# Conditioned mixture-of-experts feed-forward layer with top-2 routing of tokens

A Trainium2 kernel in raw Bass, and a series of changes to it. Each change is traced through the code, then its result is given.

The kernel projects the tokens, picks two of eight experts for each, and sorts the token slots into 39 tiles of 128 rows. The first eight tiles belong to experts 0 to 7 in order, and the expert of each later tile is read from `te` into registers. For each tile the Pool queue gathers rows, the tensor engine runs both expert layers on them, itself transposing those of the first seven tiles, the scalar engine applies Gelu, the vector engine forms the output rows, and an accumulating scatter adds them to `out`. Weights are split into high and low fp16 halves in `wsp`, partly over memory that routing used earlier. Every engine has its own instruction stream, and explicit semaphores order what the engines share of SBUF and of the eight PSUM banks.

## The inputs

The reference program's inputs, by name, type and shape:

~~~text
x: float32 [2, 1024, 256]
cond_1024: float32 [2, 256]
L0_cond_weight: float32 [256, 256]
L0_ffn_router_w: float32 [8, 256]
L0_ffn_router_b: float32 [8]
L0_ffn_lang_w: float32 [4, 256]
L0_ffn_lang_b: float32 [4]
L0_ffn_w1: float32 [8, 256, 1024]
L0_ffn_b1: float32 [8, 1024]
L0_ffn_w2: float32 [8, 1024, 256]
L0_ffn_b2: float32 [8, 256]
~~~

## The kernel

This version passes the check below. Parts that the changes do not touch are left out, as marked.

~~~python
from contextlib import ExitStack
import concourse.bass as bass
from concourse import mybir
F32, F16 = mybir.dt.float32, mybir.dt.float16
F8 = mybir.dt.float8e4
BF16 = mybir.dt.bfloat16
I16, I32, U32 = mybir.dt.int16, mybir.dt.int32, mybir.dt.uint32
ALU, ACT, AX = mybir.AluOpType, mybir.ActivationFunctionType, mybir.AxisListType
ON_PE, ON_DVE = mybir.EngineType.PE, mybir.EngineType.DVE
RED = bass.bass_isa.ReduceOp
P = 128
NB, SEQ, D = 2, 1024, 256
E, L, F = 8, 4, 1024
NR = E + L
N = NB * SEQ
T = N // P
TB = T // NB
K = 2
NT = N * K // P + E - 1
WIDE = range(E, NT)
KD, KF = D // P, F // P
GH = KF // 2
ROW = D + E
ROW16 = 2 * ROW
EPS = 1e-8
HALF = KD * F
SLOTS = 4
RING = 3
OUTS = 5
ROWS = 5
WARM = 10
AHEAD = 2
DIRECT = 3
PLACE = (0, 4, 3, 8, 2, 3, 7, 9, 6, 5, 2, 1, 0, 5, 1, 2)
SPLIT_ORDER = (0, 2, 4, 6, 9, 8, 3, 7, 11, 1, 10, 12, 13, 14, 15, 5)
HIGHS = {0: (0, 2, 4, 6, 9), 1: (8, 3), 2: (7,), 3: (11,), 5: (1, 10), 7: (12,), 9: (13,), 11: (14,), 13: (15,), 15: (5,)}
LOWS = {1: (4,), 2: (6, 9, 8, 3), 3: (7,), 4: (11,), 5: (1, 10), 7: (12,), 9: (13,), 11: (14,), 13: (15,), 15: (5,)}
GROUPS = ((0, 2, 4), (6, 8, 11), (1, 9), (3, 7), (10, 12), (5, 13), (14, 15))
GRAM_BANKS = (7, 5, 6, 7, 5, 7, 5)
EARLY_GROUPS = 3
GRAMS = {4: 4, 7: 5, 9: 6}
XACT = 5
TURNED = 7
CURS = 5
BANKS_Y = 5
WIDTH_Y = D + NR
XCHUNKS = (0, 2, 4, 8, 12, 16)
BATCH = 8
NH = 2 * RING
BIG = 1e30
MAGIC = 1.5 * float(1 << 23)
FIELD_SCALE = 268 - 64
FIELD_GELU = 27
FIELD_MAX = 254
ULP = float(1 << 23)
ROUND = 1.5 * ULP
FIELD_H = 389 - 127
FIELD_HB = 267
FIELD_O = 113 + 64
C_GELU, C_H, C_O, C_P, NCUR = KF, KF + 1, KF + 2, KF + 3, KF + 4
def adaln_moe(nc, x, cond, cw, rw, rb, lw, lb, w1, b1, w2, b2, out):
    y_rows = nc.dram_tensor("y_rows", (N + P, ROW), F32, kind="Internal").ap()
# ... lines 63 to 67 left out
    with ctx:
        def sb(name, shape, dt=F32):
            return ctx.enter_context(nc.sbuf_tensor(name, shape, dt))
        def sem(name):
            return ctx.enter_context(nc.semaphore(name))
# ... lines 73 to 83 left out
        def carve(n):
            at[0] += n
            assert at[0] <= 2 * HALF
            return scratch[:, at[0] - n:at[0]]
        W = carve(KD * D).rearrange("p (k d) -> p k d", k=KD)
        WT = carve(KD * D).rearrange("p (o i) -> p o i", o=KD)
# ... lines 90 to 115 left out
        RL = rows[0:NR, 1, 0:D]
        biasr = sb("biasr", [P, NR])
        R = sb("R", [P, KD, NR])
# ... lines 119 to 154 left out
        def share(*shape):
            n = 1
            for q in shape:
                n *= q
            route_at[0] += n
            assert route_at[0] <= 2 * HALF - (P + NT) * K * T // 2
            flat = work[:, route_at[0] - n:route_at[0]]
            return flat.rearrange("p (t e) -> p t e", t=shape[0]) if len(shape) == 2 else flat.rearrange(
                "p (k t e) -> p k t e", k=shape[0], t=shape[1])
        lg, lpp, le = share(T, NR), share(T, L + 1), share(T, L)
        tiles_i = share(NT - E, E)[0:1].bitcast(I32)
        padv = share(1, NT)[:, 0, :]
        eq, r2, oh = share(T, E), share(T, E), share(K, T, E)
        pex = payv[:, :, D:ROW]
        own = share(K, T, E)
        cmp = own[0:1].rearrange("p k t e -> p (k t e)")[:, 0:(NT - E) * E].rearrange("p (n e) -> p n e", e=E)
        h32 = pay[:, 0:2 * GH * P].rearrange("p (g n) -> p g n", g=2)
        hsp = pay[:, 2 * GH * P:2 * GH * P + NH * GH * P].bitcast(F16).rearrange(
            "p (h s c n) -> p h s c n", h=NH, s=2, c=GH)
        hraw = pay[:, 2 * GH * P:2 * GH * P + NH * GH * P].rearrange("p (h c n) -> p h c n", h=NH, c=GH)
        ohv = onehot[:, :].rearrange("p (s c) -> p s c", s=P)
        xwords = onehot[:, 0:RING * 2 * D].bitcast(F32).rearrange("p (r n) -> p r n", r=RING)
        xsp = onehot[:, 0:RING * 2 * D].rearrange("p (r s k n) -> p r s k n", r=RING, s=2, k=KD)
        outb = onehot[:, RING * 2 * D:(RING + OUTS) * 2 * D].bitcast(F32).rearrange("p (r n) -> p r n", r=OUTS)
        ps = ctx.enter_context(nc.psum_tensor("ps", [P, 8, 512], F32))
        HB, OB, XB, MB, SB, LB, RB = 0, 3, 6, 4, 5, 4, 2
        YMAX, YS, BM, BS, WS = 0, 128, 192, 384, 400
        ones_ready = sem("ones_ready"); ident_set = sem("ident_set"); ident_ready = sem("ident_ready")
        warm_ready = sem("warm_ready"); zero_ready = sem("zero_ready")
        consts = sem("consts"); iota_ready = sem("iota_ready"); consts2 = sem("consts2")
        cond_in = sem("cond_in"); cw_in = sem("cw_in"); rl_in = sem("rl_in"); b1_in = sem("b1_in"); bias_in = sem("bias_in")
        x_in = [sem(f"x_in{c}") for c in range(len(XCHUNKS) - 1)]
        w_in = [sem(f"w_in{i}") for i in range(max(PLACE) + 1)]
        b2_in = sem("b2_in"); pads_out = sem("pads_out"); x_copied = sem("x_copied"); y_written = sem("y_written")
        p_written = sem("p_written")
# ... lines 190 to 211 left out
        def parts_of(n):
            e = n // 2
            if n % 2 == 0:
                return [wsp[:, e, s * HALF:(s + 1) * HALF].rearrange("p (c d) -> p c d", d=D) for s in range(2)]
            both = wsp[:, e, 2 * HALF:4 * HALF].rearrange("p (c s d) -> p c s d", c=KF, s=2)
            return [both[:, :, s, :] for s in range(2)]
        def earlier(n):
            return [m for m in range(n) if PLACE[m] == PLACE[n]]
        def staged_flat(n):
            q = PLACE[n]
            if q < 4:
                return stage[:, q, :]
            e = (E - 1, 5, E - 2)[(q - 4) // 2]
            return wsp[:, e, q % 2 * 2 * HALF:(q % 2 + 1) * 2 * HALF].bitcast(F32)
        def staged(n):
            return staged_flat(n).rearrange("p (c d) -> p c d", d=D)
        def wait_split(eng, n):
            eng.wait_ge(w_split, SPLIT_ORDER.index(n) + 1)
        def group_of(n):
            return [n in halves for halves in GROUPS].index(True)
        def column(n):
            return [m for halves in GROUPS for m in halves].index(n)
        def of_group(ap, g):
            n = column(GROUPS[g][0])
            return ap[:, n:n + len(GROUPS[g])]
        def times_turned(j):
            return len([i for i in range(TURNED, j + 1) if i % RING == j % RING])
        def wait_turned(eng, j):
            if j < TURNED:
                eng.wait_ge(t_done, j + 1)
            else:
                eng.wait_ge(turned[j % RING], 16 * times_turned(j))
        def experts_of(engine, j, n):
            _, values = nc.values_load_multi_w_load_instructions(
                te[0:1, bass.ds(j, n)], engines=(engine,), min_val=0, max_val=E - 1,
                skip_runtime_bounds_check_because="te counts experts and is cut off at the last one")
            return values
        def lookup(engine):
            known = {}
            def expert(j):
                if j < E:
                    return j
                if j not in known:
                    n = min(BATCH, NT - j)
                    known.update(zip(range(j, j + n), experts_of(engine, j, n)))
                return known[j]
            return expert
        block = ctx.enter_context(nc.Block())
        @block.sync
        def _(sp):
# ... lines 262 to 265 left out
            sp.dma_start(b1r[:, :], b1.rearrange("e (c p) -> (e c) p", p=P)).then_inc(b1_in, 16)
            sp.dma_start(biasr[:, 0:E], rb.rearrange("(a n) -> a n", a=1).broadcast_to([P, E])).then_inc(bias_in, 16)
            sp.dma_start(biasr[:, E:NR], lb.rearrange("(a n) -> a n", a=1).broadcast_to([P, L])).then_inc(bias_in, 16)
            def load_weights(n):
                for m in earlier(n):
                    wait_split(sp, m)
                src = (w1_v if n % 2 == 0 else w2_v)[n // 2]
                dst = staged(n).rearrange("p (k a) d -> p k (a d)", k=KD if n % 2 == 0 else KF)
                sp.dma_start(dst, src).then_inc(w_in[PLACE[n]], 16)
# ... lines 275 to 292 left out
            sp.dma_start(b2bc[:, :, :].rearrange("p e d -> p (e d)"),
                         b2.rearrange("(a e) d -> a (e d)", a=1).broadcast_to([P, E * D])).then_inc(b2_in, 16)
            for j in range(RING):
                sp.wait_ge(gathered[j], 16)
# ... lines 297 to 311 left out
        def _(pool):
# ... lines 313 to 315 left out
            g.memset(ident[:, :], 0.0).then_inc(ident_set, 1)
            pool.wait_ge(ident_set, 1)
            g.affine_select(out=ident[:, :], in_=ident[:, :], compare_op=ALU.not_equal, fill=1.0, base=0,
                            pattern=[[-1, P]], channel_multiplier=1).then_inc(ident_ready, 1)
            g.memset(tri[:, :], 1.0).then_inc(consts, 1)
            g.memset(ones32[:, :], 1.0).then_inc(consts, 1)
            g.iota(first[:, :], pattern=[[-1, E]], base=E, channel_multiplier=0).then_inc(consts, 1)
            g.iota(eids[:, :], pattern=[[1, E]], base=0, channel_multiplier=0).then_inc(consts, 1)
            g.iota(over_base[:, :], pattern=[[-P, E]], base=(E - 1) * P, channel_multiplier=0).then_inc(consts, 1)
            g.memset(before[:, :, :], float(P)).then_inc(consts, 1)
            g.iota(tok1[:, :], pattern=[[0, K], [SEQ, NB], [1, TB]], base=1, channel_multiplier=TB).then_inc(consts, 1)
            g.iota(padi[:, :], pattern=[[0, 1]], base=N + 1, channel_multiplier=1).then_inc(consts, 1)
            g.iota(tiles_i[:, :, :], pattern=[[P, NT - E], [0, E]], base=0, channel_multiplier=0).then_inc(consts, 1)
            g.iota(te[:, 0:E], pattern=[[1, E]], base=0, channel_multiplier=0).then_inc(consts, 1)
            g.memset(lpp[:, :, L:L + 1], 0.0).then_inc(consts, 1)
            g.memset(rows[:, 0, :], 0.0).then_inc(zero_ready, 1)
            pool.wait_ge(consts, 11)
            g.affine_select(out=tri[:, :], in_=tri[:, :], compare_op=ALU.is_gt, fill=0.0, base=0,
                            pattern=[[1, P]], channel_multiplier=-1).then_inc(consts2, 1)
            g.affine_select(out=before[:, :, :], in_=before[:, :, :], compare_op=ALU.is_gt, fill=0.0, base=0,
                            pattern=[[1, E], [-1, E]], channel_multiplier=0).then_inc(consts2, 1)
            g.tensor_copy(ident16[:, :], ident[:, :]).then_inc(consts2, 1)
            g.tensor_copy(padf[:, :], padi[:, :]).then_inc(consts2, 1)
            g.tensor_copy(tok16[:, :], tok1[:, :]).then_inc(consts2, 1)
            g.tensor_copy(homes[:, :], eids[:, :]).then_inc(consts2, 1)
            g.iota(iota[:, :, :], pattern=[[1, P], [0, K * T]], base=0, channel_multiplier=0).then_inc(iota_ready, 1)
            def over(ap, n):
                return ap.rearrange("p (t a) -> p t a", a=1).broadcast_to([P, T, n])
            pool.wait_ge(best, 1)
            g.tensor_tensor(pex, lg[:, :, 0:E], over(s1[:, 3, :], E), ALU.subtract).then_inc(p_in, 1)
            def scale_early(g_):
                pool.wait_ge(w_raw, g_ + 1)
                g.tensor_scalar(of_group(wround, g_), of_group(wraw, g_).bitcast(I32), 2.0 ** -24, ROUND, ALU.mult,
                                ALU.add).then_inc(w_rounded, 1)
                pool.wait_ge(w_rounded, g_ + 1)
                g.tensor_scalar(of_group(wscale, g_).bitcast(I32), of_group(wround, g_), -ULP,
                                (FIELD_SCALE + 1 + ROUND) * ULP, ALU.mult, ALU.add).then_inc(w_scaled[g_], 1)
                for n in GROUPS[g_]:
                    c = column(n)
                    last = g.tensor_scalar(wt[:, n:n + 1], wround[:, c:c + 1], -(ROUND + 1), 1.0, ALU.add, ALU.mult)
                last.then_inc(w_t[g_], 1)
            scale_early(0)
            pool.wait_ge(second, 1)
            g.tensor_tensor(pe1[:, 0, :], s1[:, 4, :], s1[:, 3, :], ALU.subtract).then_inc(p_in, 1)
            pool.wait_ge(p_exp, 2)
            g.tensor_scalar(pe1[:, 2, :], pe1[:, 1, :], 1.0, None, ALU.add).then_inc(p_sum, 1)
            pool.wait_ge(p_inv, 1)
            g.tensor_tensor(pex, pex, over(pe1[:, 1, :], E), ALU.mult).then_inc(p_ready, 1)
            pool.wait_ge(p_ready, 1)
            for b in range(NB):
                g.dma_start(y_tiles[:, b, :, D:ROW], payv[:, b * TB:(b + 1) * TB, D:ROW]).then_inc(p_written, 16)
            scale_early(1)
            scale_early(2)
            def gather(j):
                g.indirect_dma_start(out=rows[:, j % ROWS, :], out_offset=None, in_=y_rows,
                                     in_offset=bass.IndirectOffsetOnAxis(ap=idx[:, j:j + 1], axis=0)
                                     ).then_inc(gathered[j % ROWS], 16)
            pool.wait_ge(y_written, 16 * 4)
            pool.wait_ge(p_written, 16 * NB)
            pool.wait_ge(pads_out, 32)
            pool.wait_ge(idx_ready, 1)
            def gather_next(j):
                wait_turned(pool, j - ROWS)
                pool.wait_ge(cur_ready, j - ROWS + 1)
                gather(j)
            for j in range(ROWS):
# ... lines 382 to 384 left out
            for j in range(NT):
                if j + ROWS + AHEAD < NT:
                    gather_next(j + ROWS + AHEAD)
                if j < NT - 3:
                    pool.wait_ge(o_read, j + 1)
                    g.tensor_scalar(outb[:, j % OUTS, :], outb[:, j % OUTS, :], cur[:, j % CURS, C_P:NCUR], None,
                                    ALU.mult).then_inc(o_ready, 1)
                    pool.wait_ge(o_ready, j + 1)
                else:
                    pool.wait_ge(o_last, j - NT + 4)
                if j == 0:
                    pool.wait_ge(x_copied, 16 * NB)
                else:
                    pool.wait_ge(added, 16 * j)
                g.indirect_dma_start(out=out, out_offset=bass.IndirectOffsetOnAxis(ap=idx[:, j:j + 1], axis=0),
                                     in_=outb[:, j % OUTS, :], in_offset=None,
                                     compute_op=ALU.add).then_inc(added, 16)
            pool.wait_ge(added, 16 * NT)
        @block.tensor
        def _(pe):
            mm, tr = nc.tensor.matmul, nc.tensor.transpose
            def keep_warm(n, bank, width):
                for _ in range(n):
                    mm(ps[:, bank, 512 - width:512], ones[:, :], ones[:, 0:1].broadcast_to([P, width]), start=True, stop=True)
# ... lines 409 to 429 left out
            def transpose_x(q):
                if 2 * q in XCHUNKS:
                    pe.wait_ge(x_in[XCHUNKS.index(2 * q)], 16)
                if q >= 2:
                    pe.wait_ge(xt_ready, q - 1)
                for t in range(2):
                    for k in range(KD):
                        last = tr(ps[:, 6 + q % 2, (t * KD + k) * P:(t * KD + k + 1) * P],
                                  xin[:, 2 * q + t, k * P:(k + 1) * P], ident[:, :])
                last.then_inc(xt_psum, 1)
# ... lines 440 to 456 left out
            def rows_of_y(t):
                pe.wait_ge(xt_ready, t // 2 + 1)
                if t >= BANKS_Y:
                    pe.wait_ge(lg_read, t - BANKS_Y + 1)
                for k in range(KD):
                    last = mm(ps[:, t % BANKS_Y, 0:WIDTH_Y], xT[:, t, k * P:(k + 1) * P], Wyr[:, t // TB, k, :],
                              start=(k == 0), stop=(k == KD - 1))
                last.then_inc(y_psum, 1)
            def gram(g):
                for h in range(g):
                    if GRAM_BANKS[h] == GRAM_BANKS[g]:
                        if h < EARLY_GROUPS:
                            pe.wait_ge(w_raw, h + 1)
                        else:
                            pe.wait_ge(w_scaled[h], 1)
                if GRAM_BANKS[g] == SB:
                    pe.wait_ge(nfb_ready, 1)
                for i, n in enumerate(GROUPS[g]):
                    pe.wait_ge(w_in[PLACE[n]], 16 * (len(earlier(n)) + 1))
                    half = staged_flat(n).bitcast(BF16).rearrange("p (a two) -> p a two", two=2)
                    for c in range(HALF // P):
                        cols = half[:, c * P:(c + 1) * P, 1]
                        last = mm(ps[:, GRAM_BANKS[g], i * P:(i + 1) * P], cols, cols, start=(c == 0),
                                  stop=(c == HALF // P - 1))
                last.then_inc(gram_done[g], 1)
            def sum_squares(g):
                if g < EARLY_GROUPS:
                    pe.wait_ge(w_sq, sum(len(h) for h in GROUPS[0:g + 1]))
                else:
                    pe.wait_ge(w_max, g - EARLY_GROUPS + 1)
                mm(ps[:, GRAM_BANKS[g], WS:WS + len(GROUPS[g])], ones32[:, :], of_group(wsum, g), start=True,
                   stop=True).then_inc(w_psum[g], 1)
            pe.wait_ge(consts, 11)
            pe.wait_ge(consts2, 6)
            pe.wait_ge(wyr_ready, 1)
            for t in range(T):
                rows_of_y(t)
                if t == 1:
                    pe.wait_ge(b1_in, 16)
                    tr(ps[:, SB, BM:BM + E * KF], b1r[:, :], ident[0:E * KF, 0:E * KF]).then_inc(b1_psum, 1)
                    transpose_x(4)
                if t == 3:
                    transpose_x(5)
                    pe.wait_ge(ym_ready, 1)
                    tr(ps[0:1, SB, YMAX:YMAX + P], ysm[:, :], ident[:, :]).then_inc(ym_psum, 1)
                if t == 4:
                    pe.wait_ge(y_max, 1)
                    mm(ps[:, SB, YS:YS + 1], ones32[0:1, :], ymax[0:1, 1:2], start=True, stop=True).then_inc(ys_psum, 1)
                    transpose_x(6)
                    transpose_x(7)
                    pe.wait_ge(b1_ready, 1)
                    pe.wait_ge(ys_ready, 1)
                    tr(ps[0:E, SB, 256:256 + P], bmx[:, :], ident[:, :]).then_inc(bm_psum, 1)
                if t == 7:
                    pe.wait_ge(b1_max, 1)
# ... lines 512 to 518 left out
            pe.wait_ge(picked, 1)
            mm(ps[:, 3, 0:E], ones[:, :], Mt[:, :], start=True, stop=True).then_inc(counted, 1)
            for h in range(2):
                place = ps[:, RB, h * T * E:(h + 1) * T * E]
                mm(place, tri[:, :], M16[:, :, :].rearrange("p t e -> p (t e)"), start=True, stop=False)
                if h:
                    mm(place.rearrange("p (t e) -> p t e", e=E), ones[:, :],
                       homes[:, :].rearrange("p (a e) -> p a e", a=1).broadcast_to([P, T, E]), start=False, stop=False)
                for t in range(T - 1):
                    last = mm(place[:, (t + 1) * E:T * E].rearrange("p (a e) -> p a e", e=E), ones[:, :],
                              M16[:, t:t + 1, :].broadcast_to([P, T - 1 - t, E]), start=False, stop=(t == T - 2))
            last.then_inc(ranked, 1)
            sum_squares(1)
            gram(2)
            keep_warm(4, 1, 512)
            sum_squares(2)
            pe.wait_ge(tok_hot, 1)
            for q in range(4):
                pe.wait_ge(hot_ready, q + 1)
                for c in range(q * K * T // 4, (q + 1) * K * T // 4):
                    last = mm(ps[:, MB, 0:NT], ohv[:, :, c], tilehot[:, :, c], start=(c == 0), stop=(c == K * T - 1))
            last.then_inc(mapped, 1)
            gram(3)
            keep_warm(WARM, 1, 512)
            expert = lookup(ON_PE)
            def transpose_rows(j):
                pe.wait_ge(gathered[j % ROWS], 16 * (j // ROWS + 1))
                if j:
                    pe.wait_ge(x_split, j)
                row = rows[:, j % ROWS, 0:D].bitcast(F16)
                to = ps[:, XB, 0:D].bitcast(F16)
                for q in range(2 * KD):
                    last = tr(to[:, q * P:(q + 1) * P], row[:, q * P:(q + 1) * P], ident16[:, :])
                last.then_inc(t_done, 1)
            def up_step(j, g, c):
                e = expert(j)
                steps = [(0, 0, 0), (0, 0, 1), (0, 1, 0), (0, 1, 1), (1, 0, 0), (1, 1, 0)]
                for q, (w, k, part) in enumerate(steps):
                    o = w * HALF + k * F + (g * GH + c) * P
                    last = mm(ps[:, HB + (2 * j + g) % RING, c * P:(c + 1) * P],
                              wsp[:, bass.ds(e, 1), o:o + P].rearrange("p a f -> p (a f)"),
                              xsp[:, j % RING, part, k, :], start=(q == 0), stop=(q == len(steps) - 1))
                return last
# ... lines 562 to 577 left out
            def blocks(up, down):
                if up is not None:
                    j, g = up
                    if j < E:
                        wait_split(pe, 2 * j)
                    if j == E:
                        pe.wait_ge(w_split, 1 + max(SPLIT_ORDER.index(n) for n in range(0, 2 * E, 2)))
                    if g == 0 and j < TURNED:
                        pe.wait_ge(x_split, j + 1)
                    elif g == 0:
                        wait_turned(pe, j)
                if down is not None:
                    j, g = down
                    if j < DIRECT:
                        pe.wait_ge(w_in[PLACE[2 * j + 1]], 16 * (len(earlier(2 * j + 1)) + 1))
                        pe.wait_ge(gelu_done, 2 * j + g + 1)
                        if j >= 2 and g == 0:
                            pe.wait_ge(o_read, j - 1)
                    else:
                        if j < E:
                            wait_split(pe, 2 * j + 1)
                        if j == E:
                            pe.wait_ge(w_split, 1 + max(SPLIT_ORDER.index(n) for n in range(1, 2 * E, 2)))
                        pe.wait_ge(h_split, 2 * (j - DIRECT) + g + 1)
                for c in range(GH):
                    if up is not None:
                        up_last = up_step(*up, c)
                    if down is not None:
                        down_last = down_step(*down, c)
                if up is not None:
                    up_last.then_inc(l1_done, 1)
                if down is not None and down[1] == 1:
                    down_last.then_inc(l2_done, 1)
            pe.wait_ge(te_ready, 1)
            expert(E)
            transpose_rows(0)
            blocks((0, 0), None)
            transpose_rows(1)
            blocks((0, 1), None)
            sum_squares(3)
            for j in range(NT):
                if j + 2 < TURNED:
                    transpose_rows(j + 2)
                if NT - 4 < j < NT - 1:
                    blocks(None, (j - 1, 1))
                    blocks((j + 1, 0), None)
                else:
                    blocks((j + 1, 0) if j + 1 < NT else None, (j - 1, 1) if j else None)
                if 2 * j in GRAMS:
                    sum_squares(GRAMS[2 * j])
                if 2 * j + 1 in GRAMS:
                    gram(GRAMS[2 * j + 1])
                blocks((j + 1, 1) if j + 1 < NT else None, (j, 0))
                if 2 * j + 1 in GRAMS:
                    sum_squares(GRAMS[2 * j + 1])
# ... lines 633 to 636 left out
        def _(act):
# ... lines 638 to 647 left out
            def copy_xt(q):
                act.wait_ge(xt_psum, q + 1)
                a.activation(xT[:, 2 * q:2 * q + 2, :], ps[:, 6 + q % 2, :].rearrange("p (t n) -> p t n", t=2),
                             ACT.Copy).then_inc(xt_ready, 1)
# ... lines 652 to 656 left out
            def gram_sums(g):
                act.wait_ge(gram_done[g], 1)
                for i, n in enumerate(GROUPS[g]):
                    k = column(n)
                    if k >= 2:
                        act.wait_ge(w_sq, k - 1)
                    a.activation(gjunk[:, k % 2, :], ps[:, GRAM_BANKS[g], i * P:(i + 1) * P], ACT.Relu,
                                 accum_out=wsum[:, k:k + 1], saturate=False).then_inc(w_sq, 1)
            def copy_sums(g):
                act.wait_ge(w_psum[g], 1)
                a.activation(of_group(wraw, g), ps[:, GRAM_BANKS[g], WS:WS + len(GROUPS[g])], ACT.Copy).then_inc(w_raw, 1)
            def split_high(n):
                if n in (8, 9):
                    act.wait_ge(idx_ready, 1)
                    act.wait_ge(te_ready, 1)
                    act.wait_ge(p_ready, 1)
                if n in (10, 11):
                    wait_split(act, 6)
                    wait_split(act, 8)
                if n in (12, 13):
                    wait_split(act, 3)
                    wait_split(act, 7)
                    act.wait_ge(l2_done, 2)
                if n in (14, 15):
                    wait_split(act, 1)
                    wait_split(act, 9)
                    wait_split(act, 13)
                    act.wait_ge(l2_done, 1)
                act.wait_ge(w_in[PLACE[n]], 16 * (len(earlier(n)) + 1))
                act.wait_ge(w_scaled[group_of(n)], 1)
                a.activation(parts_of(n)[0], staged(n), ACT.Copy,
                             scale=wscale[:, column(n):column(n) + 1]).then_inc(w_high, 1)
# ... lines 689 to 711 left out
            def copy_x(j):
                act.wait_ge(t_done, j + 1)
                a.activation(xwords[:, j % RING, :], ps[:, XB, 0:D], ACT.Copy).then_inc(x_split, 1)
            def high_h(j):
                act.wait_ge(gelu_done, 2 * j + 1)
                a.activation(hsp[:, 2 * j % NH, 0, :, :].rearrange("p c n -> p (c n)"), h32[:, 0, :], ACT.Copy,
                             scale=cur[:, j % CURS, C_H:C_H + 1]).then_inc(h_high0, 1)
            def gelus(j, g):
                if g == 0:
                    act.wait_ge(cur_ready, j + 1)
                act.wait_ge(l1_done, 2 * j + g + 1)
                if j > DIRECT:
                    act.wait_ge(h_split, 2 * (j - 1 - DIRECT) + g + 1)
                for c in range(GH):
                    cc = g * GH + c
                    to = hraw[:, (2 * j + g) % NH, c, :] if j < DIRECT else h32[:, g, c * P:(c + 1) * P]
                    last = a.activation(to, ps[:, HB + (2 * j + g) % RING, c * P:(c + 1) * P], ACT.Gelu,
                                        bias=cur[:, j % CURS, cc:cc + 1], scale=cur[:, j % CURS, C_GELU:C_GELU + 1])
                last.then_inc(gelu_done, 1)
                if j >= DIRECT and g == 0:
                    high_h(j)
            def weigh(j):
                r = j % OUTS
                act.wait_ge(o_read, j + 1)
                a.activation(outb[:, r, :], outb[:, r, :], ACT.Copy, scale=cur[:, j % CURS, C_P:NCUR]).then_inc(o_last, 1)
            copy_x(0)
            copy_x(1)
            gelus(0, 0)
            for j in range(NT):
                gelus(j, 1)
                if j + 2 < XACT:
                    copy_x(j + 2)
                for n in HIGHS.get(2 * j + 1, ()):
                    split_high(n)
                if j == NT - 2:
                    weigh(NT - 3)
                if j + 1 < NT:
                    gelus(j + 1, 0)
                for n in HIGHS.get(2 * j + 2, ()):
                    split_high(n)
            weigh(NT - 2)
            weigh(NT - 1)
        @block.vector
        def _(dve):
            v = nc.vector
            steps = [0]
            def step(ins):
                steps[0] += 1
                ins.then_inc(dve_step, 1)
                dve.wait_ge(dve_step, steps[0])
            def beside(ins):
                steps[0] += 1
                ins.then_inc(dve_step, 1)
# ... lines 765 to 770 left out
            dve.wait_ge(v_psum, 1)
            v.tensor_scalar(dv[:, 0, :], ps[:, RB, 0:KD * NB], EPS, None, ALU.add).then_inc(v_ready, 1)
            dve.wait_ge(v_root, 1)
            step(v.reciprocal(dv[:, 2, :], dv[:, 1, :]))
# ... lines 775 to 786 left out
            def max_of_x(c):
                t0, t1 = XCHUNKS[c], XCHUNKS[c + 1]
                dve.wait_ge(x_in[c], 16)
                v.tensor_reduce(xmax[:, c:c + 1], xin[:, t0:t1, :].rearrange("p t d -> p (t d)"), AX.X, ALU.max,
                                apply_absolute_value=True).then_inc(x_max, 1)
# ... lines 792 to 810 left out
            dve.wait_ge(ym_psum, 1)
            v.tensor_reduce(ymax[0:1, 0:1], ps[0:1, SB, YMAX:YMAX + P], AX.X, ALU.max).then_inc(x_bound, 1)
            dve.wait_ge(x_bound, 1)
            v.scalar_tensor_tensor(out=ymax[0:1, 1:2], in0=ymax[0:1, 0:1], scalar=float(D), in1=ymax[0:1, 0:1],
# ... lines 815 to 821 left out
            def gram_max(g):
                m = len(GROUPS[g])
                dve.wait_ge(gram_done[g], 1)
                v.tensor_reduce(of_group(wsum, g), ps[:, GRAM_BANKS[g], 0:m * P].rearrange("p (h c) -> p h c", h=m),
                                AX.X, ALU.max).then_inc(w_max, 1)
            def scale_weights(g):
                dve.wait_ge(w_psum[g], 1)
                step(v.tensor_scalar(of_group(wround, g), ps[:, GRAM_BANKS[g], WS:WS + len(GROUPS[g])].bitcast(I32), 2.0 ** -24,
                                     ROUND, ALU.mult, ALU.add))
                v.tensor_scalar(of_group(wscale, g).bitcast(I32), of_group(wround, g), -ULP,
                                (FIELD_SCALE + 1 + ROUND) * ULP, ALU.mult, ALU.add).then_inc(w_scaled[g], 1)
                for n in GROUPS[g]:
                    c = column(n)
                    last = v.tensor_scalar(wt[:, n:n + 1], wround[:, c:c + 1], -(ROUND + 1), 1.0, ALU.add, ALU.mult)
                last.then_inc(w_t[g], 1)
            def split_low(n):
                hi, lo = parts_of(n)
                dve.wait_ge(w_high, SPLIT_ORDER.index(n) + 1)
                v.scalar_tensor_tensor(out=lo, in0=staged(n), scalar=wscale[:, column(n):column(n) + 1], in1=hi,
                                       op0=ALU.mult, op1=ALU.subtract).then_inc(w_split, 1)
            def scale_of_b1(t):
                if t == 0:
                    dve.wait_ge(bm_psum, 1)
                    v.tensor_reduce(bm8[:, :], ps[0:E, SB, 256:256 + P], AX.X, ALU.max).then_inc(b1_max, 1)
                if t == 8:
                    dve.wait_ge(bs_psum, 1)
                    step(v.tensor_scalar(bfield[:, :], ps[:, SB, BS:BS + E].bitcast(I32), 23, None,
                                         ALU.logical_shift_right))
                    v.tensor_scalar(nfb[:, :], bfield[:, :], -float(FIELD_HB), -float(FIELD_MAX), ALU.add,
                                    ALU.max).then_inc(nfb_ready, 1)
# ... lines 852 to 859 left out
            def over(ap, n):
                return ap.rearrange("p (t a) -> p t a", a=1).broadcast_to([P, T, n])
            def each(ap):
                return ap.rearrange("p (a e) -> p a e", a=1).broadcast_to([P, T, E])
# ... lines 864 to 877 left out
            def pick(k, logits, m, found):
                v.tensor_reduce(s1[:, m, :], logits, AX.X, ALU.max).then_inc(found, 1)
                dve.wait_ge(found, 1)
                step(v.tensor_tensor(eq[:, :, :], logits, over(s1[:, m, :], E), ALU.is_equal))
                step(v.tensor_tensor(eq[:, :, :], eq[:, :, :], each(first[:, :]), ALU.mult))
                step(v.tensor_reduce(s1[:, 1, :], eq[:, :, :], AX.X, ALU.max))
                step(v.tensor_tensor(oh[:, k, :, :], eq[:, :, :], over(s1[:, 1, :], E), ALU.is_equal))
# ... lines 885 to 900 left out
            dve.wait_ge(ranked, 1)
            step(v.scalar_tensor_tensor(out=eq[:, :, :], in0=ps[:, RB, 0:T * E].rearrange("p (t e) -> p t e", e=E),
                                        scalar=float(P), in1=each(base[:, 1, :]), op0=ALU.is_ge, op1=ALU.mult))
            step(v.tensor_tensor(eq[:, :, :], ps[:, RB, T * E:2 * T * E].rearrange("p (t e) -> p t e", e=E), eq[:, :, :],
                                 ALU.add))
            step(v.tensor_tensor(own[:, :, :, :], oh[:, :, :, :], eq[:, :, :].rearrange(
                "p (a t) e -> p a t e", a=1).broadcast_to([P, K, T, E]), ALU.mult))
            with nc.allow_low_precision(reason="slots are whole numbers below 2^13"):
                step(v.tensor_reduce(slot[:, 0, :], own[:, :, :, :].rearrange("p k t e -> p (k t) e"), AX.X, ALU.add))
            v.tensor_scalar(slot[:, 2, :], slot[:, 0, :], P - 1, None, ALU.bitwise_and)
            step(v.tensor_scalar(slot[:, 1, :], slot[:, 0, :], 7, None, ALU.logical_shift_right))
            def every(q, n):
                return slot[:, q:q + 1, :].broadcast_to([P, n, K * T])
            dve.wait_ge(iota_ready, 1)
            v.tensor_tensor(tilehot[:, :, :], iota[:, 0:NT, :], every(1, NT), ALU.is_equal).then_inc(tile_hot, 1)
            dve.wait_ge(tile_hot, 1)
            v.tensor_tensor(tilehot[:, :, :], tilehot[:, :, :], tok16[:, :].rearrange("p (a c) -> p a c", a=1).broadcast_to(
                [P, NT, K * T]), ALU.mult).then_inc(tok_hot, 1)
            for q in range(4):
                c0, c1 = q * K * T // 4, (q + 1) * K * T // 4
                v.tensor_tensor(ohv[:, :, c0:c1], iota[:, :, c0:c1], slot[:, 2:3, c0:c1].broadcast_to([P, P, c1 - c0]),
                                ALU.is_equal).then_inc(hot_ready, 1)
            step(v.tensor_scalar(ends[0:1, 0, :], tl[0:1, 1, :], -MAGIC, float(P), ALU.add, ALU.mult))
            step(v.tensor_tensor(ends[0:1, 1, :], ends[0:1, 0, :], base[0:1, 0, :], ALU.add))
            dve.wait_ge(mapped, 1)
            step(v.tensor_scalar(padv[:, :], ps[:, MB, 0:NT], 0.0, padf[:, 0:1], ALU.is_equal, ALU.mult))
            v.scalar_tensor_tensor(out=idx[:, :], in0=ps[:, MB, 0:NT], scalar=-1.0, in1=padv[:, :],
                                   op0=ALU.add, op1=ALU.add).then_inc(idx_ready, 1)
            step(v.tensor_tensor(cmp[:, :, :], tiles_i[:, :, :],
                                 ends[0:1, 1:2, :].broadcast_to([1, NT - E, E]), ALU.is_ge))
            step(v.tensor_reduce(tef[:, :], cmp[:, :, :], AX.X, ALU.add))
            v.tensor_scalar(te[:, E:NT], tef[:, :], float(E - 1), None, ALU.min).then_inc(te_ready, 1)
            wt2 = wt[:, :].rearrange("p (e w) -> p e w", w=2)
            def gelu_table(e0, e1):
                for g in sorted({group_of(2 * e) for e in range(e0, e1)}):
                    dve.wait_ge(w_t[g], 1)
                v.tensor_scalar(tab[:, e0:e1, C_GELU].bitcast(I32), wt2[:, e0:e1, 0], yg[:, 0:1], ULP, ALU.add,
                                ALU.mult).then_inc(tab_ready, 1)
# ... lines 939 to 953 left out
            def copy_x(j):
                dve.wait_ge(t_done, j + 1)
                v.tensor_copy(xwords[:, j % RING, :], ps[:, XB, 0:D]).then_inc(x_split, 1)
            def expert_table(j):
                r, e = j % RING, expert(j)
                if j >= CURS:
                    dve.wait_ge(o_ready, j - CURS + 1)
                if j <= E:
                    dve.wait_ge(tab_ready, (1, 1, 1, 3, 3, 5, 5, 7, 8)[j])
                dve.wait_ge(gathered[j % ROWS], 16 * (j // ROWS + 1))
                n = C_GELU + 1 if j < DIRECT else C_P
                v.tensor_copy(cur[:, j % CURS, 0:n], tab[:, bass.ds(e, 1), 0:n].rearrange("p a c -> p (a c)"))
                v.tensor_copy(cur[:, j % CURS, C_P:NCUR], rows[:, j % ROWS, bass.ds(e + D, 1)]).then_inc(cur_ready, 1)
            def parts_of_h(j, g):
                return [hsp[:, (2 * j + g) % NH, part, :, :].rearrange("p c n -> p (c n)") for part in range(2)]
            def high_h(j):
                dve.wait_ge(gelu_done, 2 * j + 2)
                v.tensor_scalar(parts_of_h(j, 1)[0], h32[:, 1, :], cur[:, j % CURS, C_H:C_H + 1], None,
                                ALU.mult).then_inc(h_high1, 1)
            def low_h(j, g):
                hi, lo = parts_of_h(j, g)
                dve.wait_ge(h_high1 if g else h_high0, j - DIRECT + 1)
                v.scalar_tensor_tensor(out=lo, in0=h32[:, g, :], scalar=cur[:, j % CURS, C_H:C_H + 1], in1=hi,
                                       op0=ALU.mult, op1=ALU.subtract).then_inc(h_split, 1)
            def rows_out(j):
# ... lines 979 to 984 left out
                if j < DIRECT:
                    v.tensor_tensor(outb[:, r, :], ps[:, OB + j % 2, 0:D], b2bc[:, e, :], ALU.add).then_inc(o_read, 1)
                    return
                v.scalar_tensor_tensor(out=outb[:, r, :], in0=ps[:, OB + j % 2, 0:D], scalar=cur[:, j % CURS, C_O:C_O + 1],
                                       in1=b2bc[:, bass.ds(e, 1), :].rearrange("p a d -> p (a d)"),
                                       op0=ALU.mult, op1=ALU.add).then_inc(o_sum if j in WIDE else o_read, 1)
                if j in WIDE:
                    dve.wait_ge(o_sum, WIDE.index(j) + 1)
                    v.scalar_tensor_tensor(out=outb[:, r, :], in0=ps[:, OB + j % 2, D:2 * D], scalar=cur[:, j % CURS, C_O:C_O + 1],
                                           in1=outb[:, r, :], op0=ALU.mult, op1=ALU.add).then_inc(o_read, 1)
            gelu_table(0, 3)
            gram_max(3)
            split_low(0)
            expert_table(0)
            split_low(2)
            expert_table(1)
            scale_weights(3)
            for j in range(NT):
                if j > NT - 4:
                    rows_out(j - 1)
                if j >= DIRECT:
                    high_h(j)
                    low_h(j, 1)
# ... lines 1008 to 1038 left out
_INS = ["x", "cond_1024", "L0_cond_weight", "L0_ffn_router_w", "L0_ffn_router_b", "L0_ffn_lang_w", "L0_ffn_lang_b",
        "L0_ffn_w1", "L0_ffn_b1", "L0_ffn_w2", "L0_ffn_b2"]
def kernel(**inputs):
# ... lines 1042 to 1047 left out
    for name in _INS:
        a = _np.ascontiguousarray(inputs[name])
        arrays[f"in_{name}"] = a
        args.append(nc.dram_tensor(f"in_{name}", a.shape, _mybir.dt.from_np(a.dtype), kind="ExternalInput").ap())
    args.append(nc.dram_tensor("out_0", (N + P, D), _mybir.dt.float32, kind="ExternalOutput").ap())
# ... lines 1053 to 1056 left out
~~~

## The check

Each version is built for the chip and then run in the instruction-level simulator with its race detector on. The run must end, and the outputs must be finite and agree with the reference within bounds. A version can fail by a data race (a PSUM bank conflict among them), a semaphore race, a deadlock, NaN or inf, wrong values, a read of memory that it has not written, or a refusal by the build. The simulator fills memory that was never written with NaN and refuses most reads of bytes that still belong to an earlier tile.

## Change 1, to the kernel above

~~~diff
--- before.py
+++ after.py
@@ -28,7 +28,8 @@
 RING = 3
 OUTS = 5
 ROWS = 5
-WARM = 10
+WARM = 4
+FRONT = 8
 AHEAD = 2
 DIRECT = 3
 PLACE = (0, 4, 3, 8, 2, 3, 7, 9, 6, 5, 2, 1, 0, 5, 1, 2)
@@ -177,7 +178,7 @@
         xsp = onehot[:, 0:RING * 2 * D].rearrange("p (r s k n) -> p r s k n", r=RING, s=2, k=KD)
         outb = onehot[:, RING * 2 * D:(RING + OUTS) * 2 * D].bitcast(F32).rearrange("p (r n) -> p r n", r=OUTS)
         ps = ctx.enter_context(nc.psum_tensor("ps", [P, 8, 512], F32))
-        HB, OB, XB, MB, SB, LB, RB = 0, 3, 6, 4, 5, 4, 2
+        HB, OB, XB, MB, SB, LB, RB = 0, 3, 6, (4, 5), 5, 4, 2
         YMAX, YS, BM, BS, WS = 0, 128, 192, 384, 400
         ones_ready = sem("ones_ready"); ident_set = sem("ident_set"); ident_ready = sem("ident_ready")
         warm_ready = sem("warm_ready"); zero_ready = sem("zero_ready")
@@ -234,6 +235,8 @@
         def of_group(ap, g):
             n = column(GROUPS[g][0])
             return ap[:, n:n + len(GROUPS[g])]
+        def tiles_of(part):
+            return (0, FRONT) if part == 0 else (FRONT, NT)
         def times_turned(j):
             return len([i for i in range(TURNED, j + 1) if i % RING == j % RING])
         def wait_turned(eng, j):
@@ -367,6 +370,8 @@
             scale_early(1)
             scale_early(2)
             def gather(j):
+                if j == FRONT:
+                    pool.wait_ge(idx_ready, 2)
                 g.indirect_dma_start(out=rows[:, j % ROWS, :], out_offset=None, in_=y_rows,
                                      in_offset=bass.IndirectOffsetOnAxis(ap=idx[:, j:j + 1], axis=0)
                                      ).then_inc(gathered[j % ROWS], 16)
@@ -471,6 +476,8 @@
                             pe.wait_ge(w_scaled[h], 1)
                 if GRAM_BANKS[g] == SB:
                     pe.wait_ge(nfb_ready, 1)
+                    if g >= EARLY_GROUPS:
+                        pe.wait_ge(idx_ready, 2)
                 for i, n in enumerate(GROUPS[g]):
                     pe.wait_ge(w_in[PLACE[n]], 16 * (len(earlier(n)) + 1))
                     half = staged_flat(n).bitcast(BF16).rearrange("p (a two) -> p a two", two=2)
@@ -532,13 +539,19 @@
             gram(2)
             keep_warm(4, 1, 512)
             sum_squares(2)
-            pe.wait_ge(tok_hot, 1)
-            for q in range(4):
-                pe.wait_ge(hot_ready, q + 1)
-                for c in range(q * K * T // 4, (q + 1) * K * T // 4):
-                    last = mm(ps[:, MB, 0:NT], ohv[:, :, c], tilehot[:, :, c], start=(c == 0), stop=(c == K * T - 1))
-            last.then_inc(mapped, 1)
+            def map_slots(part):
+                n0, n1 = tiles_of(part)
+                pe.wait_ge(tok_hot, part + 1)
+                for c in range(K * T):
+                    if part == 0 and c % (K * T // 4) == 0:
+                        pe.wait_ge(hot_ready, c // (K * T // 4) + 1)
+                    last = mm(ps[:, MB[part], 0:n1 - n0], ohv[:, :, c], tilehot[:, n0:n1, c], start=(c == 0),
+                              stop=(c == K * T - 1))
+                last.then_inc(mapped, 1)
+            map_slots(0)
             gram(3)
+            pe.wait_ge(w_raw, 2)
+            map_slots(1)
             keep_warm(WARM, 1, 512)
             expert = lookup(ON_PE)
             def transpose_rows(j):
@@ -912,20 +925,31 @@
             def every(q, n):
                 return slot[:, q:q + 1, :].broadcast_to([P, n, K * T])
             dve.wait_ge(iota_ready, 1)
-            v.tensor_tensor(tilehot[:, :, :], iota[:, 0:NT, :], every(1, NT), ALU.is_equal).then_inc(tile_hot, 1)
-            dve.wait_ge(tile_hot, 1)
-            v.tensor_tensor(tilehot[:, :, :], tilehot[:, :, :], tok16[:, :].rearrange("p (a c) -> p a c", a=1).broadcast_to(
-                [P, NT, K * T]), ALU.mult).then_inc(tok_hot, 1)
+            def hot_tiles(part):
+                n0, n1 = tiles_of(part)
+                v.tensor_tensor(tilehot[:, n0:n1, :], iota[:, n0:n1, :], every(1, n1 - n0), ALU.is_equal).then_inc(tile_hot, 1)
+            def hot_tokens(part):
+                n0, n1 = tiles_of(part)
+                dve.wait_ge(tile_hot, part + 1)
+                v.tensor_tensor(tilehot[:, n0:n1, :], tilehot[:, n0:n1, :], tok16[:, :].rearrange(
+                    "p (a c) -> p a c", a=1).broadcast_to([P, n1 - n0, K * T]), ALU.mult).then_inc(tok_hot, 1)
+            def slots_out(part):
+                n0, n1 = tiles_of(part)
+                dve.wait_ge(mapped, part + 1)
+                step(v.tensor_scalar(padv[:, n0:n1], ps[:, MB[part], 0:n1 - n0], 0.0, padf[:, 0:1], ALU.is_equal, ALU.mult))
+                v.scalar_tensor_tensor(out=idx[:, n0:n1], in0=ps[:, MB[part], 0:n1 - n0], scalar=-1.0, in1=padv[:, n0:n1],
+                                       op0=ALU.add, op1=ALU.add).then_inc(idx_ready, 1)
+            hot_tiles(0)
+            hot_tokens(0)
             for q in range(4):
                 c0, c1 = q * K * T // 4, (q + 1) * K * T // 4
                 v.tensor_tensor(ohv[:, :, c0:c1], iota[:, :, c0:c1], slot[:, 2:3, c0:c1].broadcast_to([P, P, c1 - c0]),
                                 ALU.is_equal).then_inc(hot_ready, 1)
+            hot_tiles(1)
             step(v.tensor_scalar(ends[0:1, 0, :], tl[0:1, 1, :], -MAGIC, float(P), ALU.add, ALU.mult))
+            slots_out(0)
+            hot_tokens(1)
             step(v.tensor_tensor(ends[0:1, 1, :], ends[0:1, 0, :], base[0:1, 0, :], ALU.add))
-            dve.wait_ge(mapped, 1)
-            step(v.tensor_scalar(padv[:, :], ps[:, MB, 0:NT], 0.0, padf[:, 0:1], ALU.is_equal, ALU.mult))
-            v.scalar_tensor_tensor(out=idx[:, :], in0=ps[:, MB, 0:NT], scalar=-1.0, in1=padv[:, :],
-                                   op0=ALU.add, op1=ALU.add).then_inc(idx_ready, 1)
             step(v.tensor_tensor(cmp[:, :, :], tiles_i[:, :, :],
                                  ends[0:1, 1:2, :].broadcast_to([1, NT - E, E]), ALU.is_ge))
             step(v.tensor_reduce(tef[:, :], cmp[:, :, :], AX.X, ALU.add))
@@ -995,6 +1019,7 @@
             gelu_table(0, 3)
             gram_max(3)
             split_low(0)
+            slots_out(1)
             expert_table(0)
             split_low(2)
             expert_table(1)
~~~

The change maps slots to tiles in two parts, split at `FRONT`, with the second part in PSUM bank 5, and lowers `WARM` to 4. Two things are to be checked: whether every use of `tilehot` is over before `split_high` can write over memory that it shares, and whether all earlier reads of bank 5 are over before `map_slots(1)` writes it.

`map_slots(1)` reads `tilehot[:, n0:n1, c]` for tiles 8 to 38 in 32 matmuls placed behind `gram(3)`. It raises `mapped` to 2, and only then does `slots_out(1)` use `padv` and raise `idx_ready` to 2. The writer is `split_high(9)`, which `HIGHS` lists ahead of 8. Its guard under `if n in (8, 9):` begins with `act.wait_ge(idx_ready, 1)`, which `slots_out(0)` satisfies after `mapped` 1. `te_ready` follows `hot_tokens(1)` on the vector engine, which writes `tilehot`; it says nothing of the later reads. `w_scaled[2]` rests on `sum_squares(2)`, issued before `map_slots(0)`. None of these, nor `p_ready` or `w_in[5]`, counts `map_slots(1)`, so the split can overwrite `tilehot` while matmuls read it. The use of `padv` in `slots_out(1)` waits for `mapped` 2, so the `tilehot` reads come before it.

Bank 5 is in order: `gram(1)` waits for `nfb_ready`, and `pe.wait_ge(w_raw, 2)` puts `copy_sums(1)` before `map_slots(1)`. The data race on the shared memory remains.

Verdict: it fails with a data race.

Result: the version failed with a data race.

~~~text
RaceCondition: Single-core race (core 0)
WRITE(wsp) without proper synchronization with prior op READ(wsp) which is PE instruction #340, but this WRITE is only synchronized with PE instructions through #307.
Prior Instruction I-1139 :  PE Matmult wait:S[tok_hot]>=2 out=[dt.float32@ps_set+2560:[[4096, 128], [1, 31]]] in=[dt.float16@wsp_set+37120:[[65536, 128], [32, 31]], dt.float16@onehot_set:[[4096, 128], [32, 128]]] start_tensor_calc=True stop_tensor_calc=False tile_size=(128, 128) tile_position=(0, 0) 
Current Instruction I-11615 : ACT Activation wait:S[w_scaled2]>=1 out=[dt.float16@wsp_set+36864:[[65536, 128], [512, 8], [1, 256]]] in=[dt.float32@wsp_set+30720:[[32768, 128], [1, 2048]], 0, dt.float32@wscale_set+7:[[16, 128], [1, 1]], 0] func=ActivationFunctionType.Copy  update:S[w_high]++1
~~~

## Change 2, to the kernel above

~~~diff
--- before.py
+++ after.py
@@ -608,8 +608,6 @@
                     up_last.then_inc(l1_done, 1)
                 if down is not None and down[1] == 1:
                     down_last.then_inc(l2_done, 1)
-            pe.wait_ge(te_ready, 1)
-            expert(E)
             transpose_rows(0)
             blocks((0, 0), None)
             transpose_rows(1)
~~~

The change removes the tensor engine's `te_ready` wait and its early `expert(E)` call, so the first load from `te` happens where `up_step` first needs it. Two things are to be checked: whether the write of `te[:, E:NT]` is ordered before that load, and whether the routing reads of the PSUM banks that `blocks` writes are over by the first block.

One vector instruction writes all of `te[:, E:NT]` and raises `te_ready`. `expert(j)` returns `j` itself below 8, so the tensor engine's first load belongs to `up_step` in `blocks((8, 0), (6, 1))`, at j = 7. Before any `up_step`, that call meets `if j == E:` and waits for `w_split` 1 + 13 = 14. Among those 14 is `split_low(8)`, sixth in `SPLIT_ORDER`, which waits for `w_high` 6. Those six high halves include 9 and 8, and `split_high` makes both wait with `act.wait_ge(te_ready, 1)`. The write therefore precedes the load through `te_ready`, `w_high` and `w_split`.

The printed routing reads are of bank 2, `ps[:, RB, ...]`, each closed by `step`, and of bank 4, `ps[:, MB, 0:NT]`, the last of which raises `idx_ready`. What follows for `te` reads only SBUF. Pool waits for `idx_ready` before its gathers, and `transpose_rows(0)` waits for `gathered[0]` at 16. The first block stands behind that wait, so those reads are over.

Verdict: it passes the check.

Result: the version passed the check.

## Change 3, to the kernel above

~~~diff
--- before.py
+++ after.py
@@ -608,13 +608,13 @@
                     up_last.then_inc(l1_done, 1)
                 if down is not None and down[1] == 1:
                     down_last.then_inc(l2_done, 1)
-            pe.wait_ge(te_ready, 1)
-            expert(E)
             transpose_rows(0)
             blocks((0, 0), None)
             transpose_rows(1)
             blocks((0, 1), None)
             sum_squares(3)
+            pe.wait_ge(te_ready, 1)
+            expert(E)
             for j in range(NT):
                 if j + 2 < TURNED:
                     transpose_rows(j + 2)
@@ -738,13 +738,13 @@
             copy_x(1)
             gelus(0, 0)
             for j in range(NT):
+                if j == NT - 1:
+                    weigh(NT - 3)
                 gelus(j, 1)
                 if j + 2 < XACT:
                     copy_x(j + 2)
                 for n in HIGHS.get(2 * j + 1, ()):
                     split_high(n)
-                if j == NT - 2:
-                    weigh(NT - 3)
                 if j + 1 < NT:
                     gelus(j + 1, 0)
                 for n in HIGHS.get(2 * j + 2, ()):
~~~

The change moves the tensor engine's `te_ready` wait and `expert(E)` behind `sum_squares(3)`, and moves `weigh(NT - 3)` to the start of the scalar engine's last iteration. Two things are to be checked: whether the routing reads of the PSUM banks that the first `blocks` write are over by then, and whether `o_read` reaches `NT - 2` without needing `gelus(NT - 1, 1)`.

The first blocks write bank 0 and bank 1; bank 2, bank 3 and later bank 4 follow inside the loop. The vector engine's routing reads of bank 2 are closed by `step`, and its final routing read of bank 4 raises `idx_ready`. Pool executes `pool.wait_ge(idx_ready, 1)` ahead of its gathers, and `transpose_rows(0)` waits for `gathered[0]`. That chain reaches `blocks((0, 0), None)` without `te_ready`, which still stands ahead of `expert(E)` and the loop.

`weigh(36)` waits for `o_read` 37. Each tile adds one, and the 37th comes from `rows_out(36)`, called at j = 37 by `if j > NT - 4:`. Its product is `blocks(None, (36, 1))`, which waits for `h_split` 2 * 33 + 2 = 68. Behind that stands `high_h(36)` on `gelu_done` 74, raised by `gelus(36, 1)` two scalar iterations earlier. `gelus(38, 1)` is nowhere in the chain. The three `weigh` calls keep their order, so `o_last` still counts tiles 36, 37 and 38, and `outb` slot 36 % 5 = 1 has no later tile.

Verdict: it passes the check.

Result: the version passed the check.
